# A change to a kernel

A Trainium2 kernel in raw Bass. Each change is traced through the code before it is run; then its result is given, and at the end why.

## The inputs

From the reference program:

~~~python
kernel_name = 'mk_gnn_resnorm_d4_gnn_r8_17ee26'
~~~

The reference program's inputs, by name, type and shape:

~~~text
x: float32 [6250, 64]
src: int32 [200000]
dst: int32 [200000]
edge_attr_32: float32 [200000, 32]
edge_attr_4: float32 [200000, 4]
edge_type_33: int32 [200000]
edge_type_64: int32 [200000]
L0_gnn_w1: float32 [32, 32]
L0_gnn_b1: float32 [32]
L0_gnn_w2: float32 [32, 1024]
L0_gnn_b2: float32 [1024]
L1_gnn_weight: float32 [8, 64, 64]
L1_gnn_w_comp: float32 [64, 8]
L1_gnn_loop_weight: float32 [64, 64]
L1_gnn_bias: float32 [64]
L2_gnn_weight: float32 [64, 64]
L2_gnn_bias: float32 [64]
L3_gnn_relation_emb: float32 [32, 64]
~~~

## The kernel

This version passes the check below. Parts that the changes do not touch are left out, as marked.

~~~python
from contextlib import ExitStack
import concourse.bass as bass
from concourse import mybir
ALU = mybir.AluOpType
ACT = mybir.ActivationFunctionType
F32 = mybir.dt.float32
I32 = mybir.dt.int32
U32 = mybir.dt.uint32
BF16 = mybir.dt.bfloat16
AX = mybir.AxisListType.X
P = 128
N, D, E = 6250, 64, 200000
NC = (N + P - 1) // P
NPAD = NC * P
LAST = N - (NC - 1) * P
EP = 125
ET = E // EP
GS = 2 * P
BG = 8
BT = 2 * BG
NG = -(-(E + NC * (GS - 1)) // GS)
NB = -(-NG // BG)
NB += NB % 2
NG = NB * BG
NT = NG * 2
SLOTS = NG * GS
MUL, HID, SH, NBAS, NREL1 = 16, 32, 4, 8, 64
NREL3 = 32
HP = 3 * HID
RA = HP + 16
R_SH, R_SRC, R_LANE, R_COEF = HP, HP + 4, HP + 5, HP + 8
RB = 4
TW = 104
T_REL, T_SQ, T_ALPHA, T_P2, T_S, T_NORM, T_USED = 64, 96, 97, 98, 99, 100, 101
# ... lines 35 to 40 stand in the diff
CBITS = (NC - 1).bit_length()
PACK = 24 // CBITS
SEED = 2
class Chain:
    def __init__(self, eng, sem):
        self.eng, self.sem, self.n = eng, sem, 0
    def step(self, ins):
        self.n += 1
        ins.then_inc(self.sem, 1)
    def sync(self):
        self.eng.wait_ge(self.sem, self.n)
    def do(self, ins):
        self.step(ins)
        self.sync()
    def restart(self):
        self.eng.sem_clear(self.sem)
        self.n = 0
def hold(eng, turn, sem, val):
    eng.wait_ge(sem, val)
    eng.sem_inc(turn, 1)
def alloc(nc, ctx):
    def sb(name, shape, dt=F32):
        return ctx.enter_context(nc.sbuf_tensor(name, shape, dt))
    def ps(name, shape, dt=F32):
        return ctx.enter_context(nc.psum_tensor(name, shape, dt))
    def sem(name):
        return ctx.enter_context(nc.semaphore(name))
    return sb, ps, sem
def rank_phase(nc, g, x, src, dst, rec_a, rec_b):
    with ExitStack() as ctx:
        sb, ps, sem = alloc(nc, ctx)
        raw = [sb(f"raw{k}", [EP, ET], I32) for k in range(2)]
        high_i = sb("high_i", [EP, ET], I32)
        high = sb("high", [EP, ET])
        mask = sb("mask", [EP, ET])
        run = sb("run", [EP, ET])
        ones = g["ones_et"]
        acc = sb("acc", [EP, ET])
        count = sb("count", [EP, NC])
        offs = sb("offs", [EP, NC])
        gi = sb("gi", [NC, 2], I32)
        gcol = sb("gcol", [NC, 2])
        g256 = sb("g256", [NC, P])
        gidx = g["gidx"]
        maps = sb("maps", [1, NG])
        cmp = sb("cmp", [NC, NG])
        fill = sb("fill", [P, 13 * RA])
        fill_b = sb("fill_b", [P, 13 * 8 * RB])
        p_small = ps("p_small", [P, 512])
        p_map = ps("p_map", [1, 2, 512])
        p_offs = ps("p_offs", [P, 512])
        iota_done = sem("iota_done")
        fill_done = sem("fill_done")
        loaded = sem("loaded")
        x_zeroed = sem("x_zeroed")
        filled = sem("filled")
        chain_s = sem("rank_chain")
        counted = sem("counted")
        totals = sem("totals")
        grouped = sem("grouped")
        placed = sem("placed")
        compared = sem("compared")
        mapped = sem("mapped")
        block = ctx.enter_context(nc.Block())
        @block.gpsimd
        def _(pool):
            imprecise = dict(allow_small_or_imprecise_dtypes=True)
            pool.iota(g["row"][:, :], [[1, P]], base=0, channel_multiplier=0, **imprecise).then_inc(iota_done, 1)
            pool.iota(g["lane"][:, :], [[1, 1]], base=0, channel_multiplier=1, **imprecise).then_inc(iota_done, 1)
            pool.iota(gidx[:, :], [[1, NG]], base=0, channel_multiplier=0, **imprecise).then_inc(iota_done, 1)
            f = fill[:, :].rearrange("p (n r) -> p n r", r=RA)
            pool.memset(f[:, :, 0:R_LANE], 0.0).then_inc(fill_done, 1)
            pool.memset(f[:, :, R_LANE:R_LANE + 1], -1.0).then_inc(fill_done, 1)
            pool.memset(f[:, :, R_LANE + 1:RA], 0.0).then_inc(fill_done, 1)
            f = fill_b[:, :].rearrange("p (n r) -> p n r", r=RB)
            pool.memset(f[:, :, 0:1], -1.0).then_inc(fill_done, 1)
            pool.memset(f[:, :, 1:RB], 0.0).then_inc(fill_done, 1)
        @block.sync
        def _(sp):
            for k, a in enumerate((dst, src)):
                sp.dma_start(raw[k][:, :], a).then_inc(loaded, 16)
            sp.wait_ge(x_zeroed, 1)
            full = (NC - 1) * P
            sp.dma_start(g["x"][:, 0:NC - 1, :], x[0:full, :].rearrange("(c p) d -> p c d", p=P)).then_inc(loaded, 16)
            sp.dma_start(g["x"][0:LAST, NC - 1, :], x[full:N, :]).then_inc(loaded, 16)
            sp.wait_ge(fill_done, 5)
            per = SLOTS // P // 13
            ra = rec_a.rearrange("(p m n) r -> p m (n r)", p=P, n=13)
            rb = rec_b.rearrange("(p m n) r -> p m (n r)", p=P, n=13 * 8)
            m_a, m_b = per, per // 8
# ... lines 131 to 135 left out
            sp.wait_ge(loaded, 64)
        @block.tensor
        def _(pe):
            pe.wait_ge(counted, 1)
            pe.matmul(p_small[0:NC, 0:1], count[:, :], g["ones"][0:EP, 0:1], start=True, stop=True).then_inc(totals, 1)
            pe.wait_ge(grouped, 1)
            pe.matmul(p_small[0:NC, 1:2], g["tri_in"][0:NC, 0:NC], gcol[:, 0:1], start=True, stop=True).then_inc(placed, 1)
            pe.matmul(p_offs[0:EP, 0:NC], g256[:, 0:EP], g["tri"][0:NC, 0:NC], start=True, stop=False)
            pe.matmul(p_offs[0:EP, 0:NC], g["tri"][0:EP, 0:EP], count[:, :], start=False, stop=True).then_inc(placed, 1)
            pe.wait_ge(compared, 1)
            for h in range(2):
                pe.matmul(p_map[:, h, 0:NG // 2], g["ones"][0:NC, 0:1], cmp[:, h * (NG // 2):(h + 1) * (NG // 2)],
                          start=True, stop=True).then_inc(mapped, 1)
        @block.vector
        def _(dve):
# ... lines 151 to 158 left out
            dve.wait_ge(loaded, 64)
# ... lines 160 to 170 left out
            for k in range(1):
# ... lines 172 to 175 left out
                dve.drain().then_inc(counted, 1)
                dve.wait_ge(totals, k + 1)
# ... lines 178 to 181 left out
                dve.drain().then_inc(grouped, 1)
                dve.wait_ge(placed, 2 * k + 2)
# ... lines 184 to 187 left out
                dve.drain().then_inc(compared, 1)
                dve.wait_ge(mapped, 2 * k + 2)
# ... lines 190 to 206 left out
def stage_phase(nc, g, type33, stage_b):
    with ExitStack() as ctx:
        sb, _, sem = alloc(nc, ctx)
# ... lines 210 to 212 left out
        staged = sb("staged_b", [EP, ET, RB])
        loaded, chain_s, packed, stored = (sem("st_" + n) for n in ("loaded", "chain", "packed", "stored"))
        block = ctx.enter_context(nc.Block())
        @block.sync
        def _(sp):
            sp.dma_start(t33[:, :], type33).then_inc(loaded, 16)
            sp.wait_ge(packed, 1)
            sp.dma_start(stage_b[:, :, :], staged[:, :, :]).then_inc(stored, 16)
            sp.wait_ge(stored, 16)
        @block.vector
        def _(dve):
            ch = Chain(dve, chain_s)
            ch.step(dve.tensor_copy(staged[:, :, 0], g["low"][1][:, :]))
            ch.step(dve.tensor_copy(staged[:, :, 1], g["node"][0][:, :]))
            ch.step(dve.tensor_copy(staged[:, :, 3].bitcast(U32), g["slot"][1][:, :]))
            dve.wait_ge(loaded, 16)
            ch.do(dve.tensor_scalar(rel[:, :], t33[:, :], -1.0, None, ALU.add))
            ch.do(dve.tensor_scalar(neg[:, :], rel[:, :], 0.0, float(NREL3), ALU.is_lt, ALU.mult))
            ch.do(dve.tensor_tensor(staged[:, :, 2], rel[:, :], neg[:, :], ALU.add))
            dve.sem_inc(packed, 1)
def scatter_phase(nc, g, ea_t, ea4, type64, w1, b1, w_comp, rec_a):
    with ExitStack() as ctx:
        sb, ps, sem = alloc(nc, ctx)
        C = 16
        NBLK = ET // C
        W = C * EP
        K_ONE = NREL1 + HID
        K_ALL = K_ONE + 1
        M_ALL = HID + NBAS
        w_all = sb("w_all", [K_ALL, M_ALL])
        zeros = sb("zeros", [P, P], BF16)
        scrap = sb("scrap", [1, 2, HID])
        kinds = [sb(f"kinds{q}", [K_ALL, W]) for q in range(2)]
        t64 = [sb(f"t64_{q}", [NREL1, W], I32) for q in range(2)]
        rec = [sb(f"rec{q}", [EP, C, RA]) for q in range(2)]
        hid = [sb(f"hid{q}", [EP, C, HID]) for q in range(2)]
        rest = sb("hid_rest", [EP, C, HID])
        slot = [sb(f"slot{q}", [EP, C], U32) for q in range(2)]
        ohl = sb("ohl", [EP, 2, C, P], BF16)
        ohh = sb("ohh", [EP, 2, C, NC], BF16)
        p_all = [ps(f"p_all{q}", [P, 2, 512]) for q in range(2)]
        p_deg = [ps(f"p_deg{k}", [P, 512]) for k in range(2)]
        p_row = ps("s_row", [P, 512])
        mask, run, order = sb("s_mask", [EP, ET]), sb("s_run", [EP, ET]), sb("s_order", [EP, ET])
        count, offs = sb("s_count", [EP, NC + 1]), sb("s_offs", [EP, NC + 1])
        gi, gcol = sb("s_gi", [NC, 2], I32), sb("s_gcol", [NC, 2])
        g256, cmp, maps = sb("s_g256", [NC, P]), sb("s_cmp", [NC, NG]), sb("s_maps", [1, NG])
        p_mix = ps("s_mix", [P, 512])
        MAP0 = 64
        counted, totals, grouped, placed, compared, mapped, kept_map = (
            sem("s_" + n) for n in ("counted", "totals", "grouped", "placed", "compared", "mapped", "kept_map"))
        loaded = sem("s_loaded")
        w_zeroed = sem("s_w_zeroed")
        in_loaded = [sem(f"in_loaded{q}") for q in range(2)]
        sh_loaded = [sem(f"sh_loaded{q}") for q in range(2)]
        sent = [sem(f"sent{q}") for q in range(2)]
        ready = sem("s_ready")
        chain_s = sem("s_chain")
        typed = sem("typed")
        hots = sem("hots")
        edges_done = sem("edges_done")
        deg_done = sem("deg_done")
        acted = sem("acted")
        split = sem("split")
        turn = sem("s_turn")
        block = ctx.enter_context(nc.Block())
        @block.sync
        def _(sp):
            sp.wait_ge(w_zeroed, 1)
            sp.dma_start(w_all[0:NREL1, HID:M_ALL], w_comp).then_inc(loaded, 16)
            sp.dma_start(w_all[NREL1:K_ONE, 0:HID], w1).then_inc(loaded, 16)
            sp.dma_start(w_all[K_ONE:K_ALL, 0:HID], b1).then_inc(loaded, 16)
            with sp.Fori(0, NBLK // 2) as it:
                for q in range(2):
                    b = it * 2 + q
                    sp.wait_ge(edges_done, b + 1)
                    sp.dma_start(kinds[q][NREL1:K_ONE, :], ea_t[:, bass.ds(b * W, W)]).then_inc(in_loaded[q], 16)
                    sp.dma_start(t64[q][:, :], type64[:, bass.ds(b * W, W)].broadcast_to([NREL1, W])).then_inc(in_loaded[q], 16)
# ... lines 291 to 293 left out
        def _(pool):
            for q in range(2):
                pool.dma_start(scrap[:, q, :], b1).then_inc(sent[q], 16)
            with pool.Fori(0, NBLK // 2) as it:
                for q in range(2):
# ... lines 299 to 302 left out
                    for j in range(C):
                        pool.indirect_dma_start(rec_a[:, :], bass.IndirectOffsetOnAxis(ap=slot[q][:, j:j + 1], axis=0),
# ... lines 305 to 308 left out
        def _(pe):
            pe.wait_ge(ready, 1)
            pe.wait_ge(loaded, 48)
# ... lines 312 to 333 left out
            pe.wait_ge(counted, 1)
            pe.matmul(p_mix[0:NC, 0:1], count[:, 0:NC], g["ones"][0:EP, 0:1], start=True, stop=True).then_inc(totals, 1)
            pe.wait_ge(grouped, 1)
            pe.matmul(p_mix[0:NC, 1:2], g["tri_in"][0:NC, 0:NC], gcol[:, 0:1], start=True, stop=True).then_inc(placed, 1)
            pe.matmul(p_mix[0:EP, 2:2 + NC], g256[:, 0:EP], g["tri"][0:NC, 0:NC], start=True, stop=False)
            pe.matmul(p_mix[0:EP, 2:2 + NC], g["tri"][0:EP, 0:EP], count[:, 0:NC], start=False, stop=True).then_inc(placed, 1)
            pe.wait_ge(compared, 1)
            for h in range(2):
                if h:
                    pe.wait_ge(kept_map, 1)
                pe.matmul(p_mix[0:1, MAP0:MAP0 + NG // 2], g["ones"][0:NC, 0:1], cmp[:, h * (NG // 2):(h + 1) * (NG // 2)],
                          start=True, stop=True).then_inc(mapped, 1)
# ... lines 346 to 365 left out
        def _(dve):
# ... lines 367 to 387 left out
            def place_nodes():
                dve.drain().then_inc(counted, 1)
                ch.step(dve.memset(order[:, :], 0.0))
                ch.step(dve.memset(offs[:, :], 0.0))
                dve.wait_ge(totals, 1)
# ... lines 393 to 396 left out
                dve.drain().then_inc(grouped, 1)
                dve.wait_ge(placed, 2)
# ... lines 399 to 402 left out
                dve.drain().then_inc(compared, 1)
                for h in range(2):
                    dve.wait_ge(mapped, h + 1)
                    ch.do(dve.tensor_scalar(maps[:, h * (NG // 2):(h + 1) * (NG // 2)], p_mix[0:1, MAP0:MAP0 + NG // 2],
                                            float(NC - 1), None, ALU.min))
                    dve.sem_inc(kept_map, 1)
# ... lines 409 to 456 left out
def shared(g, names):
    for n in names:
        if n not in g["sems"]:
            g["sems"][n] = g["top"].enter_context(g["nc"].semaphore(n))
    return [g["sems"][n] for n in names]
def clear_shared(nc, sems):
# ... lines 463 to 474 left out
def norm_phase(nc, g, upd, scale, table, tag, bias=None, relu=False):
    with ExitStack() as ctx:
        sb, ps, sem = alloc(nc, ctx)
# ... lines 478 to 480 left out
        both = shared(g, ("n_chain", "var_done", "root_done", "x_done"))
        chain_s, var_done, root_done, x_done = both
        ctx.callback(clear_shared, nc, both)
# ... lines 484 to 516 left out
def times_phase(nc, g, src, weight, width, dst, tag, w=None):
    with ExitStack() as ctx:
        sb, ps, sem = alloc(nc, ctx)
# ... lines 520 to 525 left out
        loaded = sem("t_loaded" + tag)
        both = shared(g, ("staged", "turn_done", "copied", "out_done", "kept", "t_turn"))
        staged, turn_done, copied, out_done, kept, turn = both
        ctx.callback(clear_shared, nc, both)
        block = ctx.enter_context(nc.Block())
        @block.sync
        def _(sp):
            if weight is not None:
                sp.dma_start(w[:, :], weight).then_inc(loaded, 16)
            else:
                sp.sem_inc(loaded, 16)
            sp.wait_ge(loaded, 16)
        @block.vector
        def _(dve):
            dve.sem_inc(kept, 1)
            with dve.Fori(0, NC // K) as i:
                hold(dve, turn, kept, i + 1)
                dve.tensor_copy(stage[:, :, :], src[:, bass.ds(i * K, K), 0:D]).then_inc(staged, 1)
                hold(dve, turn, out_done, i + 1)
                dve.tensor_copy(dst[:, bass.ds(i * K, K), 0:width],
                                p_out[:, 0:K * width].rearrange("p (k d) -> p k d", d=width)).then_inc(kept, 1)
        @block.tensor
        def _(pe):
            pe.wait_ge(loaded, 16)
            with pe.Fori(0, NC // K) as i:
                hold(pe, turn, staged, i + 1)
                for k in range(K):
                    ins = pe.transpose(p_turn[:, k, :], stage[:, k, :], g["ident"][:, :])
                ins.then_inc(turn_done, 1)
                hold(pe, turn, copied, i + 1)
                for k in range(K):
                    ins = pe.matmul(p_out[:, k * width:(k + 1) * width], turned[:, k, :], w[:, :], start=True, stop=True)
                ins.then_inc(out_done, 1)
        @block.scalar
        def _(act):
            with act.Fori(0, NC // K) as i:
                hold(act, turn, turn_done, i + 1)
                act.activation(turned[:, 0:K, :], p_turn[:, 0:K, :], ACT.Copy).then_inc(copied, 1)
# ... lines 564 to 579 left out
def product_phase(nc, g, x, w2, b2, rec_a, stage_b, rec_b, acc):
    with ExitStack() as ctx:
        sb, ps, sem = alloc(nc, ctx)
# ... lines 583 to 591 left out
        idx = [sb(f"l0_idx{q}", [P, BT], U32) for q in range(2)]
# ... lines 593 to 604 left out
        loaded, rec_in = sem("l0_loaded"), [sem(f"rec_in{q}") for q in range(2)]
        gathered = [sem(f"l0_gathered{q}") for q in range(2)]
        rcb_in, rcb_sent = [sem(f"rcb_in{q}") for q in range(2)], [sem(f"rcb_sent{q}") for q in range(2)]
        turned, kept, rad_done, tile_done, msg_done, sum_done, rec_used, w_done, turn, chain_s, pc, feat_done, w_split, w_stacked, added = (
            sem("l0_" + n) for n in ("turned", "kept", "rad_done", "tile_done", "msg_done", "sum_done",
# ... lines 610 to 613 left out
        def _(sp):
            sp.dma_start(w2s[0:HID, :], w2).then_inc(loaded, 16)
            sp.dma_start(w2s[HID:HID + 1, :], b2).then_inc(loaded, 16)
# ... lines 617 to 637 left out
        def _(pool):
            ch = Chain(pool, pc)
            def one(it, q, scattering):
                b = it * 2 + q
                hold(pool, turn, rec_in[q], it * 16 + 16)
                ch.step(pool.tensor_copy(idx[q][:, :], rec[q][:, :, R_SRC]))
# ... lines 644 to 646 left out
                for j in range(BT):
                    pool.indirect_dma_start(xg[q][:, j, :], None, x[:, :],
                                            bass.IndirectOffsetOnAxis(ap=idx[q][:, j:j + 1], axis=0)).then_inc(gathered[q], 16)
                hold(pool, turn, gathered[q], it * (16 * BT) + 16 * BT)
# ... lines 651 to 665 left out
                if scattering:
                    hold(pool, turn, rcb_in[q], it * 16 + 16)
                    for j in range(BT):
                        pool.indirect_dma_start(rec_b[:, :], bass.IndirectOffsetOnAxis(ap=rcb[q][:, j, 3:4].bitcast(U32), axis=0),
# ... lines 670 to 679 left out
        def _(act):
            act.sem_inc(kept, SEED)
            with act.Fori(0, NB) as b:
                for k in range(BT // 4):
                    hold(act, turn, turned, b * (BT // 4) + k + 1)
                    hold(act, turn, rad_done, b * BT + 4 * k + 1)
                    act.activation(hid_t[k % 2][0:K3, :, :, :], p_turn[:, :, :, :], ACT.Copy).then_inc(kept, 1)
        @block.tensor
        def _(pe):
# ... lines 689 to 692 left out
            Q = BT // 4
            def turn_quad(b, q, k):
                hold(pe, turn, kept, b * Q + (k + SEED))
# ... lines 696 to 708 left out
            def first_tiles(b, q, trip):
                hold(pe, turn, rec_in[q], trip * 16 + 16)
                turn_quad(b, q, 0)
                hold(pe, turn, kept, b * Q + (1 + SEED))
# ... lines 713 to 716 left out
            def body(b, q, it, left):
                for j in range(3, BT):
                    if j % 4 == 0:
                        hold(pe, turn, kept, b * Q + (j // 4 + 1 + SEED))
# ... lines 721 to 733 left out
        def _(dve):
# ... lines 735 to 740 left out
            dve.wait_ge(loaded, 32)
# ... lines 742 to 831 left out
def relation_phase(nc, g, table, rec_a, z):
    with ExitStack() as ctx:
        sb, ps, sem = alloc(nc, ctx)
        idx = [sb(f"l1_idx{u}", [P, BT], U32) for u in range(4)]
# ... lines 836 to 843 left out
        gathered = [sem(f"l1_gathered{u}") for u in range(4)]
        both = shared(g, ["h_" + n for n in ("row_ready", "coef_ready", "coef_used", "idx_ready", "hot_done", "outer_done", "sum_done",
                                             "turn", "chain", "added")])
        row_ready, coef_ready, coef_used, idx_ready, hot_done, outer_done, sum_done, turn, chain_s, added = both
        ctx.callback(clear_shared, nc, both)
        block = ctx.enter_context(nc.Block())
        ra = rec_a.rearrange("(n p k) r -> p n k r", p=P, k=2)
        @block.sync
        def _(sp):
            sp.sem_inc(coef_ready, 4)
            with sp.Fori(0, NB // 4) as it:
                for u in range(4):
                    b = it * 4 + u
                    sp.wait_ge(coef_ready, b + 1)
                    for k in range(2):
                        sp.dma_start(coef[u][:, :, :].rearrange("p (n k) r -> p n k r", k=2)[:, :, k, :],
                                     ra[:, bass.ds(b * BG, BG), k, R_COEF:RA]).then_inc(coef_in[u], 16)
        @block.scalar
        def _(act):
            act.activation(p_row[:, 0:P], g["row"][:, :], ACT.Copy).then_inc(row_ready, 1)
            with act.Fori(0, NB // 4) as it:
                for u in range(4):
                    b = it * 4 + u
                    hold(act, turn, coef_in[u], it * 32 + 32)
                    hold(act, turn, coef_used, b + 1)
                    act.activation(p_coef[u % 2][:, 0:BT * NBAS].rearrange("p (t n) -> p t n", n=NBAS), coef[u][:, :, :], ACT.Copy).then_inc(coef_ready, 1)
        @block.gpsimd
        def _(pool):
            with pool.Fori(0, NB // 4) as it:
# ... lines 873 to 882 stand in the diff
            with pe.Fori(0, NB // 2) as it:
                for q in range(2):
                    b = it * 2 + q
                    hold(pe, turn, hot_done, b + 1)
                    for k in range(BG):
                        hold(pe, turn, outer_done, b * BG + (k + 1))
                        hold(pe, turn, added, b * BG + (k + 1))
                        for j in range(2):
                            ins = pe.matmul(p_sum[k % 4][:, :], hot[q][:, 2 * k + j, :],
                                            outer[k % 3][:, j, :, :].rearrange("p b d -> p (b d)"), start=(j == 0), stop=(j == 1))
                        ins.then_inc(sum_done, 1)
        @block.vector
        def _(dve):
            ch = Chain(dve, chain_s)
            for u in range(4):
                dve.tensor_copy(idx[u][:, :], g["src_a"][:, u * BT:(u + 1) * BT]).then_inc(idx_ready, 1)
            ch.do(dve.memset(z[:, :, :], 0.0))
            ch.restart()
            dve.sem_inc(coef_used, SEED)
            dve.sem_inc(added, 4)
            dve.wait_ge(row_ready, 1)
            lane3 = bc(p_row[:, 0:P].unsqueeze(1), [P, BT, P])
            def hots(q, b):
                ch.do(dve.tensor_tensor(hot[q][:, :, :], lane3, bc(g["lane_a"][:, bass.ds(b * BT, BT)].unsqueeze(2), [P, BT, P]),
                                        ALU.is_equal))
                dve.sem_inc(hot_done, 1)
            def body(b, u, it, left):
# ... lines 910 to 914 left out
                dve.wait_ge(gathered[u], it * (16 * BT) + 16 * BT)
# ... lines 916 to 930 left out
                    if k >= 3:
                        dve.sem_inc(added, 1)
                ch.sync()
                dve.sem_inc(coef_used, 1)
                if left == 2:
                    dve.tensor_copy(idx[u][:, :], g["src_a"][:, bass.ds((b + 4) * BT, BT)]).then_inc(idx_ready, 1)
                if left:
                    hots((u + 1) % 2, b + 1)
                for k in (BG - 2, BG - 1):
                    ch.sync()
                    add(k)
                ch.sync()
                dve.sem_inc(added, 3)
                ch.restart()
            hots(0, 0)
            ch.restart()
            quad_blocks(dve, NB, body)
def basis_phase(nc, g, z, wt, acc):
    with ExitStack() as ctx:
        sb, ps, sem = alloc(nc, ctx)
        K = NBAS * D // P
        w = sb("basis_w", [P, K, D])
        stage = sb("b_stage", [P, K, P])
        turned = sb("b_turned", [P, K, P])
        p_turn = ps("b_turn", [P, K, P])
        p_out = ps("b_out", [P, D])
        loaded, staged, turn_done, copied, out_done, kept, turn = (sem("b_" + n) for n in (
            "loaded", "staged", "turn_done", "copied", "out_done", "kept", "turn"))
        block = ctx.enter_context(nc.Block())
        @block.sync
        def _(sp):
            sp.dma_start(w[:, :, :], wt.rearrange("(k p) d -> p k d", p=P)).then_inc(loaded, 16)
            sp.wait_ge(loaded, 16)
        @block.vector
        def _(dve):
            dve.sem_inc(kept, 1)
            with dve.Fori(0, NC) as i:
                hold(dve, turn, kept, i + 1)
                dve.tensor_copy(stage[:, :, :].rearrange("p k d -> p (k d)").unsqueeze(1), z[:, bass.ds(i, 1), :]).then_inc(staged, 1)
                hold(dve, turn, out_done, i + 1)
                at = acc[:, bass.ds(i, 1), :]
                dve.tensor_tensor(at, at, p_out[:, :].unsqueeze(1), ALU.add).then_inc(kept, 1)
        @block.tensor
        def _(pe):
            pe.wait_ge(loaded, 16)
            with pe.Fori(0, NC) as i:
                hold(pe, turn, staged, i + 1)
                for k in range(K):
                    ins = pe.transpose(p_turn[:, k, :], stage[:, k, :], g["ident"][:, :])
                ins.then_inc(turn_done, 1)
                hold(pe, turn, copied, i + 1)
                for k in range(K):
                    ins = pe.matmul(p_out[:, :], turned[:, k, :], w[:, k, :], start=(k == 0), stop=(k == K - 1))
                ins.then_inc(out_done, 1)
        @block.scalar
        def _(act):
            with act.Fori(0, NC) as i:
                hold(act, turn, turn_done, i + 1)
                act.activation(turned[:, :, :], p_turn[:, :, :], ACT.Copy).then_inc(copied, 1)
def bias_phase(nc, g, bias, row, tag):
    with ExitStack() as ctx:
        _, _, sem = alloc(nc, ctx)
# ... lines 993 to 998 left out
def spread_phase(nc, g, table, acc):
    with ExitStack() as ctx:
        sb, ps, sem = alloc(nc, ctx)
        idx = [sb(f"l2_idx{u}", [P, BT], U32) for u in range(4)]
        hot = [sb(f"l2_hot{q}", [P, BT, P]) for q in range(2)]
        xg = [sb(f"l2_xg{u}", [P, BT, D]) for u in range(4)]
        p_sum = [ps(f"l2_sum{q}", [P, BG, D]) for q in range(2)]
        p_row = ps("l2_row", [P, 512])
        gathered = [sem(f"l2_gathered{u}") for u in range(4)]
        both = shared(g, ["h_" + n for n in ("row_ready", "idx_ready", "hot_done", "sum_done", "added", "turn", "chain")])
        row_ready, idx_ready, hot_done, sum_done, added, turn, chain_s = both
        ctx.callback(clear_shared, nc, both)
        block = ctx.enter_context(nc.Block())
        @block.scalar
        def _(act):
            act.activation(p_row[:, 0:P], g["row"][:, :], ACT.Copy).then_inc(row_ready, 1)
            for u in range(4):
                act.activation(idx[u][:, :], g["src_a"][:, u * BT:(u + 1) * BT], ACT.Copy).then_inc(idx_ready, 1)
            with act.Fori(0, NB // 4 - 1) as it:
                for u in range(4):
                    b = it * 4 + u
                    hold(act, turn, sum_done, b + 1)
                    act.activation(idx[u][:, :], g["src_a"][:, bass.ds((b + 4) * BT, BT)], ACT.Copy).then_inc(idx_ready, 1)
        @block.gpsimd
        def _(pool):
            with pool.Fori(0, NB // 4) as it:
# ... lines 1025 to 1033 stand in the diff
                for u in range(4):
                    b = it * 4 + u
                    hold(pe, turn, hot_done, b + 1)
                    hold(pe, turn, gathered[u], it * (16 * BT) + 16 * BT)
                    hold(pe, turn, added, b + 1)
                    for j in range(BT):
                        ins = pe.matmul(p_sum[u % 2][:, j // 2, :], hot[u % 2][:, j, :], xg[u][:, j, :], start=(j % 2 == 0),
                                        stop=(j % 2 == 1))
                    ins.then_inc(sum_done, 1)
        @block.vector
        def _(dve):
            ch = Chain(dve, chain_s)
            ch.do(dve.memset(acc[:, :, :], 0.0))
            ch.restart()
            dve.sem_inc(added, SEED)
            dve.wait_ge(row_ready, 1)
            lane3 = bc(p_row[:, 0:P].unsqueeze(1), [P, BT, P])
            def hots(q, b):
                ch.do(dve.tensor_tensor(hot[q][:, :, :], lane3,
                                        bc(g["lane_a"][:, bass.ds(b * BT, BT)].unsqueeze(2), [P, BT, P]), ALU.is_equal))
                dve.sem_inc(hot_done, 1)
            def body(b, u, it, left):
                if left:
                    hots((u + 1) % 2, b + 1)
# ... lines 1058 to 1065 left out
def scale_phase(nc, g, h, table):
    with ExitStack() as ctx:
        _, _, sem = alloc(nc, ctx)
        stored = sem("sc_stored")
        both = shared(g, ("n_chain", "var_done", "root_done", "x_done"))
        chain_s, rooted, degreed, h_done = both
        ctx.callback(clear_shared, nc, both)
# ... lines 1073 to 1093 left out
        _, _, sem = alloc(nc, ctx)
# ... lines 1095 to 1103 left out
        _, _, sem = alloc(nc, ctx)
# ... lines 1105 to 1110 left out
def load_src_order(nc, g, rec_b, rel_emb, rel_tab, rel_t):
    with ExitStack() as ctx:
        sb, ps, sem = alloc(nc, ctx)
# ... lines 1114 to 1117 left out
        both = shared(g, ("n_chain", "var_done", "root_done", "x_done"))
        chain_s, squared, rooted, turned = both
        ctx.callback(clear_shared, nc, both)
# ... lines 1121 to 1151 left out
def point_phase(nc, g, tab, parts, table, tag):
    with ExitStack() as ctx:
        sb, ps, sem = alloc(nc, ctx)
# ... lines 1155 to 1158 left out
        both = shared(g, ("pt_chain", "pt_squared", "pt_rooted", "pt_warped", "pt_done"))
        chain_s, squared, rooted, warped, done = both
        ctx.callback(clear_shared, nc, both)
# ... lines 1162 to 1203 left out
def rows_phase(nc, g, rel_tab, rel_parts, lane_rel, rows_l, rows_r, list_i, list_e):
    with ExitStack() as ctx:
        sb, ps, sem = alloc(nc, ctx)
# ... lines 1207 to 1213 left out
        both = shared(g, ("n_chain", "var_done", "root_done", "x_done"))
        turned, chain_s, staged, split = both
        ctx.callback(clear_shared, nc, both)
# ... lines 1217 to 1224 left out
        def _(dve):
# ... lines 1226 to 1237 left out
            for k in range(2):
                dve.wait_ge(turned, k + 1)
                ch.do(dve.tensor_copy(stage[k][:, :, :], p_rows[k][:, :, :]))
                dve.sem_inc(staged, 1)
        @block.sync
        def _(sp):
# ... lines 1244 to 1250 left out
            for k, rows in enumerate((rows_l, rows_r)):
                sp.wait_ge(staged, k + 1)
                sp.dma_start(rows.rearrange("o (c p e) -> (o p) c e", p=P, e=P), stage[k][:, :, :]).then_inc(stored, 16)
            sp.wait_ge(stored, 112)
def hop_phase(nc, g, parts, rel_parts, lane_rel, rows_l, rows_r, list_i, list_e, table, acc, tag):
    with ExitStack() as ctx:
        sb, ps, sem = alloc(nc, ctx)
        W, Q, H, N2 = HU * BT, HU * BT // 4, BT // 4, HU * BT // 2
        NW = NT // W
        SPAN = BT * P
        HP8 = BT // 2
        idx = [sb(f"h_idx{q}" + tag, [P, W], U32) for q in range(2)]
        ends = [sb(f"h_ends{q}" + tag, [P, 2, W], BF16) for q in range(2)]
        hot = [sb(f"h_hot{k}" + tag, [P, HP8, P]) for k in range(3)]
        rhot = sb("h_rhot" + tag, [P, W, NREL3], BF16)
        tg = [sb(f"tail{q}" + tag, [P, W, TW]) for q in range(2)]
        hg = sb("head" + tag, [P, W, T_PICK])
        rg = sb("rel" + tag, [P, W, D + 2])
        tr = sb("t_dot_r" + tag, [P, W])
        hot_t = [sb(f"hot_t{k}" + tag, [P, BT, P], BF16) for k in range(3)]
        rhot_t = [sb(f"rhot_t{k}" + tag, [3 * NREL3, BT, P], BF16) for k in range(3)]
        v2 = hot[0][:, :, :].rearrange("p t (a d) -> p (t a) d", d=D)
        sc = sb("sc" + tag, [P, 38, W])
        p_head = [ps(f"h_head{k}" + tag, [P, 4, P]) for k in range(3)]
        p_rel = [ps(f"h_rel{k}" + tag, [P, 4, P]) for k in range(2)]
        p_sum = [ps(f"h_sum{k}" + tag, [P, BG, D]) for k in range(2)]
        p_row = ps("h_row" + tag, [P, 512])
        gathered = [sem(f"h_gathered{q}" + tag) for q in range(2)]
        both = shared(g, ["h_" + n for n in ("hot_done", "edge_hot", "picked", "taken", "rel_taken", "sum_done", "tails_used", "tails_read", "ends_used",
                                             "turn", "row_ready", "chain", "asked", "told", "relu_done", "added", "scaled",
                                             "rows_in0", "rows_in1", "rows_in2", "idx_in0", "idx_in1", "ends_in0", "ends_in1")])
        (hot_done, edge_hot, picked, taken, rel_taken, sum_done, tails_used, tails_read, ends_used, turn, row_ready, chain_s, asked, told,
         relu_done, added, scaled) = both[:17]
        rows_in, idx_in, ends_in = both[17:20], both[20:22], both[22:24]
        ctx.callback(clear_shared, nc, both)
        block = ctx.enter_context(nc.Block())
        @block.sync
        def _(sp):
            def lists(b, q):
                sp.dma_start(idx[q][:, :], list_i[:, bass.ds(b, 1), :].rearrange("p o w -> p (o w)")).then_inc(idx_in[q], 16)
            def edge_ends(b, q):
                sp.dma_start(ends[q][:, :, :].rearrange("p k w -> p (k w)"),
                             list_e[:, bass.ds(b, 1), :, :].rearrange("p o k w -> p (o k w)")).then_inc(ends_in[q], 16)
            def rows(b, u):
                h = u % 3
                hold(sp, turn, picked, b * Q + AHEAD + (0, H * 2 - Q, H * 3 - Q, H)[u])
                at = bass.ds((b * HU + u) * SPAN, SPAN)
                sp.dma_start(hot_t[h][:, :, :].rearrange("p t e -> p (t e)"),
                             rows_l[:, at].broadcast_to([P, SPAN])).then_inc(rows_in[h], 16)
                sp.dma_start(rhot_t[h][:, :, :].rearrange("p t e -> p (t e)"),
                             rows_r[:, at].broadcast_to([3 * NREL3, SPAN])).then_inc(rows_in[h], 16)
            def body(b, q, it, left):
                if left == 2:
                    hold(sp, turn, tails_read, b + 2)
                    lists(b + 2, q)
                if left:
                    rows(b + 1, 3)
                if left == 2:
                    rows(b + 2, 1)
                    hold(sp, turn, ends_used, b + 2)
                    edge_ends(b + 2, q)
                    rows(b + 2, 2)
                    rows(b + 2, 0)
            for b in range(2):
                lists(b, b)
                edge_ends(b, b)
                for u in (1, 2, 0):
                    rows(b, u)
                if b == 0:
                    rows(0, 3)
            all_blocks(sp, NW, body)
        @block.gpsimd
        def _(pool):
            with pool.Fori(0, NW // 2) as it:
                for q in range(2):
                    b = it * 2 + q
                    hold(pool, turn, idx_in[q], it * 16 + 16)
# ... lines 1328 to 1337 stand in the diff
                return chunks(pe, g["map"][1], b * (N2 // PACK) + u)
            def pick(b, k, chunk):
                u, i = k // H, k % H
                if k == 0 or k == 3 * H:
                    hold(pe, turn, hot_done, b * HU + (3 if k == 0 else 4))
                hold(pe, turn, taken, b * Q + (max(0, k - 2) + 1))
                for j in range(4):
                    for part in range(3):
                        pe.matmul(p_head[k % 3][:, j, 0:T_PICK], hot_t[u % 3][:, 4 * i + j, :],
                                  parts[:, bass.ds(chunk[k // 2][2 * (k % 2) + j // 2], 1), part, :], start=(part == 0), stop=(part == 2))
                hold(pe, turn, rel_taken, b * Q + (k + 1))
                for j in range(4):
                    ins = pe.matmul(p_rel[k % 2][:, j, 0:D + 2], rhot_t[u % 3][:, 4 * i + j, :], rel_parts[:, :], start=True, stop=True)
                ins.then_inc(picked, 1)
            def body(b, q, it, left):
                chunk = {}
                for u in range(HU):
                    if left:
                        for w in (u, u + HU):
                            chunk[w] = words(b + 1, w)
                    hold(pe, turn, added, b * HU + (u + 1))
                    hold(pe, turn, relu_done, b * HU + (u + 1))
                    for j in range(u * BT, u * BT + BT):
                        if j % HP8 == 0:
                            hold(pe, turn, edge_hot, b * (2 * HU) + (j // HP8 + 1))
# ... lines 1363 to 1366 left out
                    if left:
                        for k in range(2 * u, 2 * u + 2 if u < HU - 1 else Q):
                            pick(b + 1, k, chunk)
            pe.sem_inc(picked, AHEAD)
            first = {w: words(0, w) for w in range(2 * HU)}
# ... lines 1372 to 1377 left out
        def _(act):
# ... lines 1379 to 1387 left out
            def body(b, q, it, left):
                hold(act, turn, asked, b * (5 + HU) + 1)
                act.activation(sc[:, T:T + 2, :], sc[:, NORM:NORM + 2, :], ACT.Tanh).then_inc(told, 1)
                hold(act, turn, asked, b * (5 + HU) + 2)
                act.activation(sc[:, ROOTS:ROOTS + 2, :], sc[:, ROOTS_IN:ROOTS_IN + 2, :], ACT.Sqrt).then_inc(told, 1)
                hold(act, turn, asked, b * (5 + HU) + 3)
                act.activation(sc[:, SUB, :], sc[:, SUB_IN, :], ACT.Sqrt).then_inc(told, 1)
                hold(act, turn, asked, b * (5 + HU) + 4)
                act.activation(sc[:, LOG, :], sc[:, LOG_IN, :], ACT.Ln).then_inc(told, 1)
                hold(act, turn, asked, b * (5 + HU) + 5)
                relations(0)
                relations(1)
                for u in range(HU):
                    z = slice(u * BT, u * BT + BT)
                    hold(act, turn, asked, b * (5 + HU) + (6 + u))
# ... lines 1403 to 1409 left out
                if left:
                    quads(b + 1, range(2 * HU - 2, Q))
# ... lines 1412 to 1417 left out
        def _(dve):
# ... lines 1419 to 1421 left out
            dve.sem_inc(tails_used, 2 * HU)
# ... lines 1423 to 1426 left out
            lane3 = bc(p_row[:, 0:P].unsqueeze(1), [P, HP8, P])
            rel3 = bc(p_row[:, 0:NREL3].unsqueeze(1), [P, W, NREL3])
            tt, ts, stt = dve.tensor_tensor, dve.tensor_scalar, dve.scalar_tensor_tensor
            MUL_, ADD, SUB_ = ALU.mult, ALU.add, ALU.subtract
            def unit(u):
                return slice(u * BT, u * BT + BT)
            def compares(b, u):
                h = u % 3
                dve.wait_ge(rows_in[h], (b * 2 + (u // 3 + 1)) * 32 if h == 0 else (b + 1) * 32)
                ch.step(ts(hot_t[h][:, :, :], hot_t[h][:, :, :], g["lane"][:, 0:1], None, ALU.is_equal))
                ch.step(ts(rhot_t[h][:, :, :], rhot_t[h][:, :, :], lane_rel[:, 0:1], None, ALU.is_equal))
                ch.sync()
                dve.sem_inc(hot_done, 1)
            def hots(q, b, m):
                z = slice(m * HP8, m * HP8 + HP8)
                if m >= 3:
                    dve.wait_ge(sum_done, b * (2 * HU) + (m - 2))
                ch.do(tt(hot[m % 3][:, :, :], lane3, bc(ends[q][:, 0, z].unsqueeze(2), [P, HP8, P]), ALU.is_equal))
                dve.sem_inc(edge_hot, 1)
            def relation_hots(q, it):
                dve.wait_ge(ends_in[q], it * 16 + 16)
                ch.do(tt(rhot[:, :, :], rel3, bc(ends[q][:, 1, :].unsqueeze(2), [P, W, NREL3]), ALU.is_equal))
            def with_relation(vec, out, u):
                ch.do(tt(v2[:, :, 0:NREL3], vec[:, unit(u), T_REL:T_REL + NREL3], rhot[:, unit(u), :], MUL_))
                ch.do(dve.tensor_reduce(out[:, unit(u)], v2[:, :, 0:NREL3], AX, ADD))
            def tails(q, it):
                dve.wait_ge(gathered[q], it * (16 * W) + 16 * W)
                for u in range(HU):
                    with_relation(tg[q], tr, u)
                dve.sem_inc(tails_read, 1)
            def heads(q, b):
                t = tg[q]
                for u in range(HU):
                    z = unit(u)
                    dve.wait_ge(taken, b * Q + ((u + 1) * H + 1))
                    with_relation(hg, sc[:, HV + 1, :], u)
                    ch.do(tt(v2[:, :, :], hg[:, z, 0:D], t[:, z, 0:D], MUL_))
                    ch.do(dve.tensor_reduce(sc[:, HV, z], v2[:, :, :], AX, ADD))
                dve.wait_ge(rel_taken, b * Q + (Q + 2))
                ch.step(dve.tensor_copy(sc[:, NORM, :], t[:, :, T_NORM]))
                ch.step(dve.tensor_copy(sc[:, NORM + 1, :], rg[:, :, D + 1]))
                ch.step(dve.tensor_copy(sc[:, VV, :], t[:, :, T_SQ]))
                ch.step(dve.tensor_copy(sc[:, VV + 1, :], rg[:, :, D]))
                ch.sync()
            def body(b, q, it, left):
                h, t, r = hg, tg[q], rg
                def op(f):
                    for half in range(2):
                        z = slice(half * (W // 2), (half + 1) * (W // 2))
                        def S(i):
                            return sc[:, i, z]
                        def S2(i):
                            return sc[:, i:i + 2, z]
                        def E(c):
                            return h[:, z, c]
                        def B2(a):
                            return bc(a.unsqueeze(1), [P, 2, W // 2])
# ... lines 1484 to 1605 left out
                def add_unit(u):
                    dve.wait_ge(sum_done, b * (2 * HU) + (2 * u + 2))
                    add_groups(dve, ch, chunk[u * BG:u * BG + BG], acc, lambda k: p_sum[u % 2][:, k:k + 1, :])
                    dve.sem_inc(added, 1)
                for u in range(HU):
# ... lines 1611 to 1618 left out
                    dve.sem_inc(tails_used, 1)
                    dve.wait_ge(scaled, b * HU + (u + 1))
# ... lines 1621 to 1642 left out
def unit_phase(nc, g, acc, ent, ent_from, ent_to, tab, tag):
    with ExitStack() as ctx:
        sb, ps, sem = alloc(nc, ctx)
        sq = sb("u_sq" + tag, [P, NC, D])
        t = sb("u_t" + tag, [P, 3, NC])
        kept = sem("u_kept" + tag)
        both = shared(g, ("u_chain", "u_squared", "u_rooted", "u_done"))
        chain_s, squared, rooted, done = both
        ctx.callback(clear_shared, nc, both)
        block = ctx.enter_context(nc.Block())
        @block.vector
        def _(dve):
# ... lines 1655 to 1664 left out
            dve.wait_ge(kept, 16)
# ... lines 1666 to 1669 left out
        def _(sp):
            sp.dma_start(ent[:, :, :], ent_from.rearrange("(c p) d -> p c d", p=P)).then_inc(kept, 16)
            if ent_to is not None:
                sp.wait_ge(done, 1)
                store_nodes(sp, ent_to, ent, D, kept)
                sp.wait_ge(kept, 48)
# ... lines 1676 to 1681 left out
        _, _, sem = alloc(nc, ctx)
# ... lines 1683 to 1690 left out
        _, _, sem = alloc(nc, ctx)
# ... lines 1692 to 1698 left out
def run(nc, x, src, dst, ea_t, ea4, type33, type64, w1, b1, w2, b2, wt, w_comp, loop_w, bias1, w_l2, bias2, rel_emb, out):
# ... lines 1700 to 1704 left out
    list_i = nc.dram_tensor("list_i", (P, NT // (HU * BT), HU * BT), U32, kind="Internal").ap()
    list_e = nc.dram_tensor("list_e", (P, NT // (HU * BT), 2, HU * BT), BF16, kind="Internal").ap()
# ... lines 1707 to 1710 left out
        sb, _, _ = alloc(nc, top)
# ... lines 1712 to 1823 left out
~~~

## The check

Each version is built for the chip and then run in the instruction-level simulator with its race detector on. The run must end, and the outputs must be finite and agree with the reference within bounds. A version can fail by a data race, a semaphore race, a deadlock, NaN or inf, wrong values, a read of memory that it has not written, or a refusal by the build. The simulator fills memory that was never written with NaN and refuses most reads of bytes that still belong to an earlier tile.

## Change 1, to the kernel above

~~~diff
--- before.py
+++ after.py
@@ -35,6 +35,7 @@
 T_PICK = T_S + 1
 HU = 4
 AHEAD = 16
+BEHIND = 2
 LN_EPS = 1e-5
 TINY = 1e-15
 TANH_ONE = 7.99881172180175781
@@ -873,10 +874,10 @@
                 for u in range(4):
                     hold(pool, turn, idx_ready, it * 4 + (u + 1))
                     for j in range(BT):
+                        if j == BT // 2:
+                            hold(pool, turn, gathered[u], it * (16 * BT) + 16 * BEHIND)
                         pool.indirect_dma_start(xg[u][:, j, :], None, table[:, :],
                                                 bass.IndirectOffsetOnAxis(ap=idx[u][:, j:j + 1], axis=0)).then_inc(gathered[u], 16)
-                        if j % 8 == 7:
-                            hold(pool, turn, gathered[u], it * (16 * BT) + 16 * (j + 1))
         @block.tensor
         def _(pe):
             pe.sem_inc(sum_done, SEED)
@@ -1025,9 +1026,10 @@
                 for u in range(4):
                     hold(pool, turn, idx_ready, it * 4 + (u + 1))
                     for j in range(BT):
+                        if j == BT // 2:
+                            hold(pool, turn, gathered[u], it * (16 * BT) + 16 * BEHIND)
                         pool.indirect_dma_start(xg[u][:, j, :], None, table[:, :],
                                                 bass.IndirectOffsetOnAxis(ap=idx[u][:, j:j + 1], axis=0)).then_inc(gathered[u], 16)
-                    hold(pool, turn, gathered[u], it * (16 * BT) + 16 * BT)
         @block.tensor
         def _(pe):
             with pe.Fori(0, NB // 4) as it:
@@ -1328,10 +1330,10 @@
                     for j in range(W):
                         if j % BT == 0:
                             hold(pool, turn, tails_used, b * HU + (j // BT + 1))
+                        if j % 8 == 0 and j >= BT:
+                            hold(pool, turn, gathered[q], it * (16 * W) + 16 * (j - 8))
                         pool.indirect_dma_start(tg[q][:, j, :], None, table[:, :],
                                                 bass.IndirectOffsetOnAxis(ap=idx[q][:, j:j + 1], axis=0)).then_inc(gathered[q], 16)
-                        if j % 8 == 7:
-                            hold(pool, turn, gathered[q], it * (16 * W) + 16 * (j + 1))
         @block.tensor
         def _(pe):
             def words(b, u):
~~~

### Trace

1. The diff, in order.
 - `BEHIND = 2` is a new module constant.
 - `relation_phase`, Pool: the wait on `gathered[u]` after every eighth gather goes. One wait at `j == BT // 2`, for `it * (16 * BT) + 16 * BEHIND`, comes in. It touches semaphore `l1_gathered{u}`, tiles `xg[u]` and lists `idx[u]`.
 - `spread_phase`, Pool: the wait after all 16 gathers goes and the same mid-loop wait comes in. It touches `l2_gathered{u}`, `xg[u]`, `idx[u]`.
 - `hop_phase`, Pool: the wait for all issued gathers after `j % 8 == 7` goes. A wait for `16 * (j - 8)` at `j % 8 == 0 and j >= BT` comes in. It touches `h_gathered{q}`, `tg[q]`, `idx[q]`.

2. Sizes. BT = 16. E + 49*255 = 212495 gives 831 groups of 256, so 104 blocks of 8; NB = 104, NT = 1664. W = HU * BT = 64, NW = 26. `BEHIND` is defined before any use. No tile changes shape, so no space changes.

3. Can a new threshold never be reached? In `relation_phase` trip it = 0, u = 0, eight gathers are issued before j = 8, worth 128; the wait asks 32. At it = 1 the base is 256, and the earlier trip gave exactly 16 * 16 = 256, so 288 is reachable; the last trip, it = 25, has base 6400 and asks 6432 with 6528 issued. In `hop_phase`, j = 16 asks 128 with 256 issued, and j = 56 asks 768 with 896 issued. Every target lies below what is issued, so there is no hang here.

4. Does removing the final Pool wait expose the tiles or the lists? In `spread_phase`, PE waits `gathered[u], it * (16 * BT) + 16 * BT` before its matmuls, and Activation rewrites `idx[u]` only after `sum_done` reaches b + 1. In `relation_phase` the vector engine waits `gathered[u]` for the full 256 per trip before its rewrite of `idx[u]`, whose increment of `idx_ready` frees Pool. Both readers wait for the total, and the next trip for a slot starts behind them.

5. The same for `hop_phase`. `tails` waits `it * (16 * W) + 16 * W` and then increments `tails_read`; SP holds on `tails_read` before `lists(b + 2, q)` overwrites `idx[q]`. Pool passes `tails_used` before overwriting `tg[q]`; the `sem_inc(tails_used, 1)` in the unit loop is printed, its neighbours left out. The full-count waits of the data's readers survive.

6. Which increments meet the new waits? Take `relation_phase`, it = 0, u = 0. Before the wait, gathers j = 0..7 are issued with `then_inc(gathered[u], 16)`, and nothing orders their completions. The wait is for 32. The intended reading is gathers 0 and 1. On the SWDGE path all 16 engines each post a +1 to the semaphore, finishing independently; the Trainium skill's page on DMA states that an intermediate value does not tell which bytes have landed, and that two transfers in flight on one semaphore can fill each other's count. Any 32 of 128 increments can satisfy it.

7. Did the removed form have this property? At j = 7 it asked 128 with exactly 128 issued, at j = 15 it asked 256 with 256 issued: only the full sum could meet each. The new value is partial: 32 of 128 in `relation_phase` and `spread_phase`, 128 of 256 at j = 16 in `hop_phase`, 256 of 384 at j = 24.

8. Could an earlier line make it exact? Pool's only other hold inside the loop is `idx_ready` before j = 0 (or `tails_used` every 16), which says nothing of gathers 0..7. Issue order on the Pool queue is not completion order. Nothing closes it. The wait guards no data, only the number in flight, so values would stay right; but a wait whose condition different increments can meet is itself the fault that the detector looks for.

9. Other places. Pool instructions and operands keep their forms, so no build rule is touched. Descriptor ring depth rises to at most 24 gathers within a unit of `hop_phase`; capacity cannot be formed from these lines.

10. Weighing. Data ordering holds through the consumers' full waits, and no deadlock appears. The partial waits on semaphores shared by several DMAs in flight occur on every trip in all three phases, beginning with the first. The forecast is a semaphore race at whichever of these phases runs first.

Verdict before the run: it fails with a semaphore race (chance of passing: 20 in 100).

### Result

The version failed with a semaphore race.

~~~text
SemaphoreRace: Pool (I-3887) waits for semaphore $173 l1_gathered0 >= 32, which can be met by Pool (I-3860) (incremented it to 16), Pool (I-3863) (incremented it to 32) and also by Pool (I-3878) (incremented it to 112), Pool (I-3881) (incremented it to 128): on hardware the wait may pass after either.
~~~

## Trying a fix

Step 6 found it: on l1_gathered0 the wait for 32 can be met by the increments to 16 and 32 or by those to 112 and 128. Each Pool wait must count every gather issued: 128 at j = 8, and 16 * j in hop_phase.

~~~diff
--- before.py
+++ after.py
@@ -36,5 +36,5 @@
 HU = 4
 AHEAD = 16
-BEHIND = 2
+BEHIND = BT // 2
 LN_EPS = 1e-5
 TINY = 1e-15
@@ -1332,5 +1332,5 @@
                             hold(pool, turn, tails_used, b * HU + (j // BT + 1))
                         if j % 8 == 0 and j >= BT:
-                            hold(pool, turn, gathered[q], it * (16 * W) + 16 * (j - 8))
+                            hold(pool, turn, gathered[q], it * (16 * W) + 16 * j)
                         pool.indirect_dma_start(tg[q][:, j, :], None, table[:, :],
                                                 bass.IndirectOffsetOnAxis(ap=idx[q][:, j:j + 1], axis=0)).then_inc(gathered[q], 16)
~~~

Each wait now equals the sum issued, and later gathers follow it. Across trips, idx_ready comes after a reader's full wait in two phases; in hop_phase tails_read and idx_in do the same, likely, since the tails_read seed is left out. All targets remain reachable. Up to 16 gathers stay open in relation_phase, 24 in spread_phase and hop_phase. Ring capacity and hidden ordering are the remaining risks, both modest. Chance of passing: 85 in 100.

The patched version passed the check.

The pass confirms that waits for all issued gathers close the race; it ran in the simulator, not on a chip. The patch cures the fault. `hop_phase` gives up most of the larger window: it drains its semaphore at every eighth gather from `j = 16`, as it did before the change, and only the old waits after `j = 7` and `j = 63` stay removed. "Up to 16 gathers stay open in relation_phase, 24 in spread_phase" is false: Pool's waits allow 32 in each, 8 per semaphore over four. The order through `tails_read` was a guess, because the lines that seed it are left out.

## Why change 1 failed

A threshold names definite gathers only when every increment that it does not count is ordered after the wait, or after the increments that it counts. The gathers issued before the wait have no such order among them, so here the threshold must equal their full sum; the DMA skill page gives the ground, since 16 engines finish independently. Before the change each Pool wait on these semaphores asked for everything issued on its semaphore, so only the full sum met it. Increments issued later are ordered after the wait and cannot meet it.

On a chip the hold guards no data: consumers wait for full counts, so passing early changes no value, likely only how many gathers are in flight. Whether the Pool descriptor rings bear that depth is not settled, and not run.

The trace in hindsight. Steps 6 and 7 decided it. Step 9 is false: "at most 24 gathers within a unit of `hop_phase`". A unit has 16 gathers; after each wait the shortfall is 8 gathers' worth, growing to 16 before the next, so 16 gathers' worth per semaphore. Counted as unfinished gathers, 24 is no bound: the 768 increments asked at `j = 56` can lie as 13 or 14 on each of the 56 gathers issued by then, so that none of them has finished, and 8 more are issued after that wait. Step 8's list of Pool's other holds also omits the one on `idx_in[q]` in `hop_phase`, which says nothing of the block's own gathers either.

The result settles that `relation_phase` trips first. The `spread_phase` and `hop_phase` faults of step 7 were never shown by a run of their own; the patched version has neither, since its waits ask for everything issued on their semaphore. Ring capacity on a chip stays open. Step 5 left the neighbours of the `tails_used` increment unread.

To carry over. When a throttle on DMAs in flight is moved, compare each wait's value with everything already issued on that semaphore; a value short of the full sum can be met by any of the unordered completions, even if it guards no data. A smaller value is safe only where the increments left out are ordered after the wait or after the increments counted.
